# A change to a kernel

A Trainium2 kernel in Tile for eight cores. Each change is traced through the code before it is run; then its result is given, and at the end why.

## The inputs

From the reference program:

~~~python
kernel_name = 'mk_flamingo_gated_d1_seqx_r4_b92c81'
~~~

The reference program's inputs, by name, type and shape, before any split over the cores:

~~~text
x: bfloat16 [2, 1024, 256]
ctx_1024: bfloat16 [2, 77, 256]
g_xattn: bfloat16 [1]
g_ffn: bfloat16 [1]
L0_xattn_ln_gamma: bfloat16 [256]
L0_xattn_ln_beta: bfloat16 [256]
L0_xattn_w_q: bfloat16 [256, 1024]
L0_xattn_w_kv: bfloat16 [256, 2048]
L0_xattn_w_out: bfloat16 [1024, 256]
L0_xattn_b_out: bfloat16 [256]
L0_xattn_gate: bfloat16 [1]
L0_ffn_clip_x: bfloat16 [1]
L0_ffn_clip_down: bfloat16 [1]
L0_ffn_w_gate: bfloat16 [704, 256]
L0_ffn_w_up: bfloat16 [704, 256]
L0_ffn_w_down: bfloat16 [256, 704]
~~~

## The kernel

This version passes the check below.

~~~python
from concourse import mybir, bass
from concourse.libnrt import (
    PhysicalAddress,
    get_dma_mask_from_physical,
    logical_to_physical_core_id,
)
F32 = mybir.dt.float32
BF = mybir.dt.bfloat16
I16 = mybir.dt.int16
I8 = mybir.dt.int8
ALU = mybir.AluOpType
AF = mybir.ActivationFunctionType
X = mybir.AxisListType.X
EPS = 1e-5
ALL = ("core_a", "core_b", "hbm")
def input_shard_spec():
    return {
        "x": ("core_a", ("core_b", "hbm"), None),
        "ctx_1024": ("core_a", None, None),
        "L0_ffn_w_gate": (ALL, None),
        "L0_ffn_w_up": (ALL, None),
        "L0_ffn_w_down": (ALL, None),
    }
def kernel(tc, ins, outs):
    nc = tc.nc
    out = outs[0]
    V, S, G, T = nc.vector, nc.scalar, nc.gpsimd, nc.tensor
    groups = [list(range(8))]
    with (
        tc.sbuf_pool(name="sb", bufs=1) as sb,
        tc.psum_pool(name="ps", bufs=1) as ps,
        tc.manual_schedule(),
    ):
        def st(shape, dt, name):
            return sb.tile(shape, dt, name=name)
        def pt(bank, name, shape=[128, 512], dt=F32):
            return ps.tile(shape, dt, name=name, offset=bank * 2048)
        xt = [st([128, 256], BF, f"xt{t}") for t in range(2)]
        ctx = st([77, 256], BF, "ctxt")
        wk = [st([128, 2, 512], BF, f"wk{h}") for h in range(2)]
        wq = [st([128, 2, 512], BF, f"wq{h}") for h in range(2)]
        wvt = st([128, 2, 2, 512], BF, "wvt")
        wv = [wvt[:, h] for h in range(2)]
        wo = st([128, 8, 256], BF, "wo")
        bo = st([128, 256], BF, "bo")
        bo1 = st([128, 256], F32, "bo1")
        xb = [st([128, 256], BF, f"xb{t}") for t in range(2)]
        gb = st([128, 2, 2], BF, "gb")
        scl = st([128, 5], BF, "scl")
        gun = st([88, 2, 256], BF, "gun")
        dn = st([32, 704], BF, "dn")
        idf = st([128, 128], F32, "idf")
        idb = st([128, 128], BF, "idb")
        wrm = st([128, 256], BF, "wrm")
        GU = st([128, 4, 704], BF, "GU")
        WD = st([128, 7, 256], BF, "WD")
        gus = st([128, 4, 88], BF, "gus")
        wds = st([128, 7, 32], BF, "wds")
        ev1 = st([128, 16], F32, "ev1")
        ev2 = st([128, 8], F32, "ev2")
        full0 = st([128, 8, 256], BF, "full0")
        full = [full0[:], wvt[:].rearrange("p h c (r d) -> p (h c r) d", d=256)]
        nmx = [st([128, 2, 128], BF, f"nmx{g}") for g in range(2)]
        Va = [st([77, 8, 65], BF, f"Va{n}") for n in range(2)]
        epsb = st([128, 2], F32, "epsb")
        mone = st([128, 5], F32, "mone")
        tiny = st([128, 2], F32, "tiny")
        wps = [pt(1, "wps0", [128, 256])]
        def warm(n):
            for _ in range(n):
                T.matmul(wps[-1][:], lhsT=wrm[:, 0:128], rhs=wrm[:], start=True, stop=True)
        w_q = ins["L0_xattn_w_q"][:, :].rearrange("(c p) n -> p c n", p=128)
        w_kv = ins["L0_xattn_w_kv"][:, :].rearrange("(c p) n -> p c n", p=128)
        x_v = ins["x"][0].rearrange("(p t) d -> t p d", t=2)
        nc.sync.dma_start(out=xt[0][:], in_=x_v[0])
        nc.scalar.dma_start(out=xt[1][:], in_=x_v[1])
        nc.gpsimd.dma_start(out=ctx[:], in_=ins["ctx_1024"][0])
        first = wk[0][:]
        for dst, src in ((first, w_kv[:, :, 0:512]), (wv[0], w_kv[:, :, 1024:1536]), (wq[0][:], w_q[:, :, 0:512]),
                         (wq[1][:], w_q[:, :, 512:1024]), (wk[1][:], w_kv[:, :, 512:1024]), (wv[1], w_kv[:, :, 1536:2048])):
            nc.sync.dma_start(out=dst, in_=src)
            if dst is first:
                for k, nm in enumerate(("ln_gamma", "ln_beta")):
                    nc.sync.dma_start(out=gb[:, k], in_=ins["L0_xattn_" + nm][:].rearrange("(c p) -> p c", p=128))
        for k, nm in enumerate(("g_xattn", "L0_xattn_gate", "g_ffn", "L0_ffn_clip_x", "L0_ffn_clip_down")):
            nc.sync.dma_start(out=scl[:, k:k + 1], in_=ins[nm][:].partition_broadcast(128))
        nc.sync.dma_start(out=bo[:], in_=ins["L0_xattn_b_out"][:].partition_broadcast(128))
        nc.sync.dma_start(out=gun[:, 0], in_=ins["L0_ffn_w_gate"][:, :])
        nc.sync.dma_start(out=gun[:, 1], in_=ins["L0_ffn_w_up"][:, :])
        nc.sync.dma_start(out=wo[:], in_=ins["L0_xattn_w_out"][:, :].rearrange("(c p) n -> p c n", p=128))
        V.memset(wrm[:], 1.0)
        V.memset(tiny[:], 0.0)
        V.memset(epsb[:, 0:1], EPS)
        V.memset(epsb[:, 1:2], EPS * EPS)
        V.memset(mone[:], -1.0)
        G.memset(idb[:], 0.0)
        G.affine_select(out=idb[:], in_=idb[:], compare_op=ALU.not_equal, fill=1.0, base=0,
                        pattern=[[-1, 128]], channel_multiplier=1)
        for n in range(2):
            G.memset(Va[n][:, :, 64:65], 1.0)
        nc.gpsimd.dma_start(out=dn[:], in_=ins["L0_ffn_w_down"][:, :])
        G.tensor_copy(idf[:], idb[:])
        for g in range(2):
            V.memset(nmx[g][:], 0.0)
        V.memset(full0[:], 0.0)
        G.memset(wds[:, 5:7], 0.0)
        S.preload_act_table_set("natural_log_exp_and_others")
        warm(11)
        cp = pt(6, "cp", [128, 2, 80], BF)
        for c in range(2):
            T.transpose(cp[:, c, 0:77], ctx[:, c * 128:(c + 1) * 128], idb[0:77, 0:77])
        warm(2)
        cT = st([128, 2, 77], BF, "cT")
        sta = [st([128, 6], F32, f"sta{t}") for t in range(2)]
        mv = st([128, 2, 2], F32, "mv")
        lv = st([128, 2], F32, "lv")
        rs = st([128, 2], F32, "rs")
        xn = [st([128, 256], BF, f"xn{t}") for t in range(2)]
        for t in range(2):
            V.bn_stats(sta[t][:], xt[t][:])
        for t in range(2):
            V.bn_aggr(mv[:, t], sta[t][:])
        S.activation(lv[:], mv[:, :, 1], AF.Ln, scale=1.0 + EPS, bias=epsb[:, 1:2])
        S.activation(rs[:], lv[:], AF.Exp, scale=-0.5)
        V.tensor_copy(cT[:], cp[:, :, 0:77])
        kT = [st([128, 4, 77], BF, f"kT{g}") for g in range(2)]
        def k_half(g):
            kp = pt(g, f"kp{g}")
            for j in range(4):
                for c in range(2):
                    T.matmul(kp[:, j * 77:(j + 1) * 77], lhsT=wk[g][:, c, j * 128:(j + 1) * 128],
                             rhs=cT[:, c], start=(c == 0), stop=(c == 1))
            return kp
        def k_ev(g, kp):
            S.activation(kT[g][:].rearrange("p j k -> p (j k)"), kp[:, 0:308], AF.Copy, scale=0.125)
        kp0 = k_half(0)
        gbf = st([128, 2, 2], F32, "gbf")
        xp = [pt(2 + c, f"xp{c}", [128, 256], BF) for c in range(2)]
        am_w = st([88, 2], F32, "am_w")
        sw = st([88, 2], F32, "sw")
        iw = st([88, 2], F32, "iw")
        am_d = st([32, 1], F32, "am_d")
        sd = st([32, 1], F32, "sd")
        id_ = st([32, 1], F32, "id_")
        for t in range(2):
            V.tensor_scalar(xn[t][:], xt[t][:], mv[:, t, 0:1], rs[:, t:t + 1], op0=ALU.subtract, op1=ALU.mult)
        V.tensor_copy(gbf[:], gb[:])
        for w in range(2):
            T.matmul(wps[-1][:, 0:128], lhsT=wrm[:, 0:128], rhs=wrm[:, 0:128], start=True, stop=True)
        for t in range(2):
            for c in range(2):
                T.transpose(xp[c][:, t * 128:(t + 1) * 128], xn[t][:, c * 128:(c + 1) * 128], idb[:])
        Vp = [pt(7 - n, f"vp{n}") for n in range(1)]
        def v_mm(n, c, lo, hi, start, stop):
            T.matmul(Vp[n][0:77, lo:hi], lhsT=cT[:, c], rhs=wv[n][:, c, lo:hi], start=start, stop=stop)
        for c in range(2):
            v_mm(0, c, 0, 512, c == 0, c == 1)
        xT = [st([128, 256], BF, f"xT{c}") for c in range(2)]
        V.tensor_scalar(xT[0][:], xp[0][:], gbf[:, 0, 0:1], gbf[:, 1, 0:1], op0=ALU.mult, op1=ALU.add)
        S.activation(xT[1][:], xp[1][:], AF.Identity, scale=gbf[:, 0, 1:2], bias=gbf[:, 1, 1:2])
        k_ev(0, kp0)
        V.tensor_reduce(am_d[:], dn[:], axis=X, op=ALU.max, apply_absolute_value=True)
        qT = [st([128, 2, 256], BF, f"qT{q}") for q in range(4)]
        nmT = [st([128, 256], BF, f"nmT{g}") for g in range(2)]
        q0 = [st([128, 256], BF, f"q0{jj}") for jj in range(2)]
        def qv(u, jj):
            return q0[jj] if u == 0 else qT[u][:, jj]
        eT = [st([77, 2, 2, 256], BF, f"eT{u}") for u in range(4)]
        def q_mm(dst, q, jjs):
            for c in range(2):
                for n, jj in enumerate(jjs):
                    j = (q % 2) * 2 + jj
                    T.matmul(dst[:, n * 256:(n + 1) * 256], lhsT=wq[q // 2][:, c, j * 128:(j + 1) * 128], rhs=xT[c][:],
                             start=(c == 0 and n == 0), stop=(c == 1 and n == len(jjs) - 1))
        def q_unit(q, bank):
            qp = pt(bank, f"qp{q}")
            q_mm(qp, q, (0, 1))
            S.copy(qT[q][:].rearrange("p j k -> p (j k)"), qp[:])
        def s_mm(u, bank):
            sp = pt(bank, f"sp{u}", [128, 2, 512])
            for t in range(2):
                for jj in range(2):
                    for par in range(2):
                        lo, hi = par * 64, par * 64 + 64
                        o = (t * 2 + jj) * 77
                        T.matmul(sp[:, par, o:o + 77], lhsT=qv(u, jj)[lo:hi, t * 128:(t + 1) * 128],
                                 rhs=kT[u // 2][lo:hi, (u % 2) * 2 + jj], start=True, stop=True)
            return sp
        def s_max(u, sp):
            o = 2 * (u % 2)
            V.tensor_reduce(nmx[u // 2][:].rearrange("p t (b q) -> p b t q", b=2)[:, :, :, o:o + 2],
                            sp[:, :, 0:308].rearrange("p b (t j k) -> p b t j k", t=2, k=77), axis=X, op=ALU.max, negate=True)
        def nm_mm(n, bank):
            np_ = pt(bank, f"np{n}", [128, 256], BF)
            for t in range(2):
                T.transpose(np_[:, t * 128:(t + 1) * 128], nmx[n][:, t], idb[:])
            return np_
        def e_scores(u, bank):
            sp = pt(bank, f"ep{u}", [128, 2, 512])
            for jj in range(2):
                for par in range(2):
                    lo, hi = par * 64, par * 64 + 64
                    T.matmul(sp[0:77, par, jj * 256:(jj + 1) * 256], lhsT=kT[u // 2][lo:hi, (u % 2) * 2 + jj],
                             rhs=qv(u, jj)[lo:hi, :], start=(jj == 0), stop=False)
            return sp
        def e_exp(u, sp):
            for jj in range(2):
                for par in range(2):
                    lo, hi = par * 64, par * 64 + 64
                    r = lo + 2 * (u % 2) + jj
                    T.matmul(sp[0:77, par, jj * 256:(jj + 1) * 256], lhsT=idb[lo:hi, r:r + 1].to_broadcast([64, 77]),
                             rhs=nmT[u // 2][lo:hi, :], start=False, stop=(jj == 1))
        def e_act(u, sp):
            S.activation(eT[u][:].rearrange("p b j s -> p b (j s)"), sp[0:77], AF.Exp)
        ge = st([128, 5], F32, "ge")
        gr = st([128, 5], F32, "gr")
        th = st([128, 3], F32, "th")
        sg = st([128, 2], F32, "sg")
        c1 = st([128, 1], F32, "c1")
        for jj in range(2):
            qp = pt(4 + jj, f"qp0{jj}", [128, 256])
            q_mm(qp, 0, (jj,))
            (V.tensor_copy if jj else S.copy)(q0[jj][:], qp[:])
        guq = [st([88, 256], I8, f"guq{k}") for k in range(2)]
        gud = [st([88, 256], BF, f"gud{k}") for k in range(2)]
        ids = st([128, 128], F32, "ids")
        idg = st([128, 128], F32, "idg")
        idr = [st([128, 128], F32, f"idr{t}") for t in range(2)]
        dnq = st([32, 704], I8, "dnq")
        dnd = st([32, 704], BF, "dnd")
        q_unit(1, 6)
        q_unit(2, 0)
        V.tensor_copy(Va[0][:, :, 0:64], Vp[0][0:77, :].rearrange("p (h d) -> p h d", d=64))
        G.tensor_scalar(sd[:], am_d[:], 1.0 / 127.0, None, op0=ALU.mult)
        G.tensor_tensor(id_[:], sd[:], mone[0:32, 0:1], op=ALU.pow)
        G.tensor_scalar(dnq[:], dn[:], id_[:, 0:1], None, op0=ALU.mult)
        osb = [st([128, 2, 4, 64], BF, f"osb{u}") for u in range(4)]
        oT = [st([128, 2, 2, 128], BF, f"oT{u}") for u in range(3)]
        oT3 = [st([128, 2, 128], BF, f"oT3{t}") for t in range(2)]
        def av(u, bank):
            op = pt(bank, f"av{u}", [128, 2, 512])
            for t in range(2):
                for h in range(4):
                    T.matmul(op[:, t, h * 65:(h + 1) * 65], lhsT=eT[u][:, h % 2, h // 2, t * 128:(t + 1) * 128],
                             rhs=Va[u // 2][:, (u % 2) * 4 + h], start=True, stop=True)
            return op[:, :, 0:260].rearrange("p t (h e) -> p t h e", e=65)
        rec = [st([128, 2, 4], F32, f"rec{u}") for u in range(4)]
        def av_rec(u, ov):
            V.reciprocal(rec[u][:], ov[:, :, :, 64])
        def av_ev(u, ov):
            V.tensor_tensor(osb[u][:], ov[:, :, :, 0:64],
                            rec[u][:].unsqueeze(3).to_broadcast([128, 2, 4, 64]), op=ALU.mult)
        def o_t(u, bank):
            tp = pt(bank, f"tp{u}", [128, 2, 2, 128], BF)
            for t in range(2):
                for jj in range(2):
                    T.transpose(tp[:, t, jj], osb[u][:, t, 2 * jj:2 * jj + 2].rearrange("p h d -> p (h d)"), idb[:])
            return tp
        def o_ev(u, tp):
            if u == 0:
                V.tensor_scalar(oT[u][:], tp[:], c1[:, 0:1], None, op0=ALU.mult)
            elif u == 1:
                S.activation(oT[u][:], tp[:], AF.Copy, scale=c1[:, 0:1])
            elif u == 2:
                S.copy(oT[u][:], tp[:])
            else:
                for t in range(2):
                    S.copy(oT3[t][:], tp[:, t])
        def proj(u, t):
            for jj in range(2):
                T.matmul(yp[t][:, 0:256], lhsT=oT3[t][:, jj] if u == 3 else oT[u][:, t, jj], rhs=wo[:, 2 * u + jj],
                         start=False, stop=(u == 3 and jj == 1))
        def gu_t():
            gp = pt(1, "gp", [128, 4, 88], BF)
            for k in range(2):
                for c in range(2):
                    T.transpose(gp[:, 2 * k + c], gud[k][:, c * 128:(c + 1) * 128], idb[0:88, 0:88])
            S.copy(gus[:], gp[:])
        sp0 = s_mm(0, 2)
        s_max(0, sp0)
        k_ev(1, k_half(1))
        sp1 = s_mm(1, 4)
        s_max(1, sp1)
        q_unit(3, 6)
        sp2 = s_mm(2, 2)
        s_max(2, sp2)
        ep0 = e_scores(0, 0)
        np0 = nm_mm(0, 7)
        S.activation(ge[:, 0:3], scl[:, 0:3], AF.Exp, scale=2.0)
        S.activation(ge[:, 3:5], scl[:, 3:5], AF.Exp, scale=-1.0)
        S.copy(nmT[0][:], np0[:])
        G.tensor_scalar(ge[:], ge[:], 1.0, None, op0=ALU.add)
        G.tensor_tensor(gr[:, 0:3], ge[:, 0:3], mone[:, 0:3], op=ALU.pow)
        G.tensor_scalar(th[:], gr[:, 0:3], -2.0, 1.0, op0=ALU.mult, op1=ALU.add)
        G.tensor_tensor(c1[:], th[:, 0:1], th[:, 1:2], op=ALU.mult)
        G.tensor_scalar(bo1[:], bo[:], c1[:, 0:1], None, op0=ALU.mult)
        for t in range(2):
            G.tensor_tensor(xb[t][:], xt[t][:], bo1[:], op=ALU.add)
        sp3 = s_mm(3, 4)
        s_max(3, sp3)
        Vp.append(pt(6, "vp1"))
        v_mm(1, 0, 0, 512, True, False)
        e_exp(0, ep0)
        e_act(0, ep0)
        ep1 = e_scores(1, 2)
        e_exp(1, ep1)
        e_act(1, ep1)
        np2 = nm_mm(1, 7)
        V.tensor_copy(nmT[1][:], np2[:])
        v_mm(1, 1, 0, 512, False, True)
        S.activation(Va[1][:, :, 0:64], Vp[1][0:77, :].rearrange("p (h d) -> p h d", d=64), AF.Copy, scale=c1[0:77, 0:1])
        ep2 = e_scores(2, 4)
        e_exp(2, ep2)
        e_act(2, ep2)
        ov0 = av(0, 0)
        ov1 = av(1, 2)
        V.tensor_reduce(am_w[:], gun[:], axis=X, op=ALU.max, apply_absolute_value=True)
        av_rec(0, ov0)
        V.tensor_scalar(sw[:], am_w[:], 1.0 / 127.0, None, op0=ALU.mult)
        av_ev(0, ov0)
        av_rec(1, ov1)
        V.reciprocal(iw[:], sw[:])
        for k in range(2):
            G.tensor_scalar(guq[k][:], gun[:, k], iw[:, k:k + 1], None, op0=ALU.mult)
            G.tensor_scalar(gud[k][:], guq[k][:], sw[:, k:k + 1], None, op0=ALU.mult)
        ep3 = e_scores(3, 6)
        e_exp(3, ep3)
        e_act(3, ep3)
        av_ev(1, ov1)
        o_ev(0, o_t(0, 0))
        ov2 = av(2, 4)
        av_rec(2, ov2)
        av_ev(2, ov2)
        yp = [pt(2 + t, f"yp{t}") for t in range(2)]
        for t in range(2):
            T.matmul(yp[t][:, 0:256], lhsT=idb[:], rhs=xb[t][:], start=True, stop=False)
        o_ev(1, o_t(1, 1))
        ov3 = av(3, 6)
        av_rec(3, ov3)
        av_ev(3, ov3)
        for t in range(2):
            proj(0, t)
        o_ev(2, o_t(2, 4))
        wps.append(pt(5, "wps1", [128, 256]))
        for t in range(2):
            proj(1, t)
        o_ev(3, o_t(3, 0))
        V.reciprocal(gr[:, 3:5], ge[:, 3:5])
        V.tensor_scalar(sg[:], gr[:, 3:5], 1.0 / 127.0, None, op0=ALU.mult)
        V.tensor_scalar(idg[:], idf[:], sg[:, 0:1], None, op0=ALU.mult)
        V.tensor_scalar(ids[:], idf[:], sg[:, 1:2], None, op0=ALU.mult)
        V.tensor_scalar(dnd[:], dnq[:], sd[:, 0:1], None, op0=ALU.mult)
        for u in (2, 3):
            for t in range(2):
                proj(u, t)
        gu_t()
        warm(11)
        coll = tc.collective(replica_groups=groups, shared_outs=[GU[:], WD[:], ev1[:], ev2[:], full[0], full[1]], sems=6)
        cc = coll.__enter__()
        i0 = cc.remote_dma_broadcast_einops(GU[:], gus[:], remote_sem=cc.sems[0], repeat="R p a j -> S p a (R j)")
        stb = [st([128, 6], F32, f"stb{t}") for t in range(2)]
        mv2 = st([128, 2, 2], F32, "mvb")
        ve2 = st([128, 2], F32, "veb")
        rs2 = st([128, 2], F32, "rsb")
        nrs = st([128, 1], F32, "nrs")
        xc = [st([128, 256], F32, f"xc{t}") for t in range(2)]
        xn2 = [st([128, 256], F32, f"xnb{t}") for t in range(2)]
        ax = [st([128, 1], F32, f"ax{t}") for t in range(2)]
        x2 = [st([128, 256], F32, f"x2{t}") for t in range(2)]
        for t in range(2):
            V.bn_stats(stb[t][:], yp[t][:, 0:256])
        for t in range(2):
            V.bn_aggr(mv2[:, t], stb[t][:])
        S.activation(ve2[:], mv2[:, :, 1], AF.Ln, bias=epsb[:, 0:1])
        S.activation(rs2[:], ve2[:], AF.Exp, scale=-0.5)
        S.activation(xc[1][:], yp[1][:, 0:256], AF.Identity, scale=-1.0, bias=mv2[:, 1, 0:1])
        S.activation(idr[1][:], idg[:], AF.Copy, scale=rs2[:, 1:2])
        V.tensor_scalar(xc[0][:], yp[0][:, 0:256], mv2[:, 0, 0:1], None, op0=ALU.subtract)
        S.activation(xn2[0][:], xc[0][:], AF.Copy, scale=rs2[:, 0:1])
        V.tensor_reduce(ax[0][:], xc[0][:], axis=X, op=ALU.max, apply_absolute_value=True)
        V.tensor_scalar(idr[0][:], idg[:], rs2[:, 0:1], None, op0=ALU.mult)
        G.tensor_scalar(nrs[:], rs2[:, 1:2], -1.0, None, op0=ALU.mult)
        S.activation(xn2[1][:], xc[1][:], AF.Copy, scale=nrs[:, 0:1])
        S.activation(tiny[:, 1:2], tiny[:, 0:1], AF.Silu)
        V.tensor_reduce(ax[1][:], xc[1][:], axis=X, op=ALU.max, apply_absolute_value=True)
        x2p = [pt(c, f"x2p{c}") for c in range(2)]
        ap1 = [pt(b, f"ap1{b}", [128, 128], F32) for b in (6, 4)]
        for t in range(2):
            T.matmul(ap1[t][:], lhsT=ax[t][:].to_broadcast([128, 128]), rhs=idr[t][:], start=True, stop=True)
        for t in range(2):
            for c in range(2):
                T.transpose(x2p[c][:, t * 128:(t + 1) * 128], xn2[t][:, c * 128:(c + 1) * 128], idf[:])
        x2T = [st([128, 256], F32, f"x2T{c}") for c in range(2)]
        sm1 = st([128, 2], F32, "sm1")
        for t in range(2):
            V.tensor_reduce(sm1[:, t:t + 1], ap1[t][:], axis=X, op=ALU.max)
        for c in range(2):
            V.tensor_copy(x2T[c][:], x2p[c][:, 0:256])
        i2 = cc.remote_dma_broadcast_einops(ev1[:], sm1[:], remote_sem=cc.sems[2], repeat="R p f -> S p (R f)")
        dp = pt(7, "dp", [128, 6, 32], BF)
        for c in range(5):
            T.transpose(dp[:, c], dnd[:, c * 128:(c + 1) * 128], idb[0:32, 0:32])
        for b in range(2):
            T.transpose(dp[b * 64:(b + 1) * 64, 5], dnd[:, 640:704], idb[0:32, 0:32])
        cc.wait_inc(cc.sems[2], i2, acquire=[ev1[:]])
        sx = st([128, 1], F32, "sx")
        isx = st([128, 1], F32, "isx")
        V.tensor_reduce(sx[:], ev1[:], axis=X, op=ALU.max)
        V.reciprocal(isx[:], sx[:])
        cc.wait_inc(cc.sems[0], i0, acquire=[GU[:]])
        xqi = [st([128, 256], I16, f"xqi{c}") for c in range(2)]
        xq = [st([128, 256], BF, f"xq{c}") for c in range(2)]
        S.activation(xqi[1][:], x2T[1][:], AF.Copy, scale=isx[:, 0:1])
        S.copy(wds[:, 0:5], dp[:, 0:5])
        S.copy(wds[0:64, 5], dp[0:64, 5])
        S.copy(wds[64:128, 6], dp[64:128, 5])
        i1 = cc.remote_dma_broadcast_einops(WD[:], wds[:], remote_sem=cc.sems[1], repeat="R p a j -> S p a (R j)")
        V.tensor_scalar(xqi[0][:], x2T[0][:], isx[:, 0:1], 127.0, op0=ALU.mult, op1=ALU.min)
        V.tensor_scalar(xq[0][:], xqi[0][:], -128.0, None, op0=ALU.max)
        V.tensor_scalar(xq[1][:], xqi[1][:], 127.0, -128.0, op0=ALU.min, op1=ALU.max)
        sl = [st([128, 256], F32, f"sl{k}") for k in range(6)]
        hA = st([128, 4, 256], F32, "hA")
        hB = st([128, 2, 256], F32, "hB")
        amx = st([128, 5], F32, "amx")
        uc = [st([128, 256], F32, f"uc{i}") for i in range(2)]
        am2m = st([128, 1], F32, "am2m")
        ht = {0: hA[:, 0], 2: hA[:, 1], 4: hA[:, 2], 1: hB[:, 0], 3: hB[:, 1], 5: hA[:, 3, 0:128]}
        warm(7)
        def gate_up(dst, w, i):
            for c in range(2):
                if i < 5:
                    T.matmul(dst, lhsT=GU[:, 2 * w + c, i * 128:(i + 1) * 128], rhs=xq[c][:], start=(c == 0), stop=(c == 1))
                else:
                    for t in range(2):
                        T.matmul(dst[t * 64:(t + 1) * 64, :], lhsT=GU[:, 2 * w + c, 640:704],
                                 rhs=xq[c][:, t * 128:(t + 1) * 128], start=(c == 0), stop=(c == 1))
        def h_mul(i, up):
            V.tensor_tensor(ht[i], sl[i][:, 0:256] if i < 5 else sl[i][:, 0:128], up, op=ALU.mult)
        def h_pool(i, up):
            S.copy(uc[i // 2][:], up)
            G.tensor_tensor(ht[i], sl[i][:], uc[i // 2][:], op=ALU.mult)
        def h_max(i):
            V.tensor_reduce(amx[:, i:i + 1], ht[i], axis=X, op=ALU.max, apply_absolute_value=True)
        bank = {0: (0, 1), 1: (7, 6), 2: (0, 4), 3: (7, 5), 4: (0, 1), 5: (6, 4)}
        late = {0: (0,), 1: (), 2: (1, 2), 3: (), 4: (), 5: (3,)}
        for i in range(6):
            n = 256 if i < 5 else 128
            gp_ = pt(bank[i][0], f"hg{i}")
            gate_up(gp_[:, 0:n], 0, i)
            S.activation(sl[i][:, 0:n], gp_[:, 0:n], AF.Silu, scale=sx[:, 0:1])
            up = pt(bank[i][1], f"hu{i}")
            gate_up(up[:, 0:n], 1, i)
            (h_pool if i in (1, 3) else h_mul)(i, up[:, 0:n])
            for j in late[i]:
                h_max(j)
        V.tensor_reduce(amx[:, 4:5], hA[:, 2:4].rearrange("p a b -> p (a b)")[:, 0:384], axis=X, op=ALU.max, apply_absolute_value=True)
        for t in range(2):
            S.copy(x2[t][:], yp[t][:, 0:256])
        wps.append(pt(5, "wps2", [128, 256]))
        V.tensor_reduce(am2m[:], amx[:], axis=X, op=ALU.max)
        ap2 = pt(6, "ap2", [128, 128], F32)
        warm(6)
        T.matmul(ap2[:], lhsT=am2m[:].to_broadcast([128, 128]), rhs=ids[:], start=True, stop=True)
        sm2 = st([128, 1], F32, "sm2")
        V.tensor_reduce(sm2[:], ap2[:], axis=X, op=ALU.max)
        i3 = cc.remote_dma_broadcast_einops(ev2[:], sm2[:], remote_sem=cc.sems[3], repeat="R p f -> S p (R f)")
        cc.wait_inc(cc.sems[3], i3, acquire=[ev2[:]])
        cc.wait_inc(cc.sems[1], i1, acquire=[WD[:]])
        sh = st([128, 1], F32, "sh")
        ish = st([128, 1], F32, "ish")
        c2 = st([128, 1], F32, "c2")
        V.tensor_reduce(sh[:], ev2[:], axis=X, op=ALU.max)
        V.reciprocal(ish[:], sh[:])
        quant = {}
        def q_a(name, src, eng):
            shape = [128] + [n for n in src.shape[1:]]
            hi = st(shape, I16, f"hi{name}")
            quant[name] = [hi, st(shape, BF, f"hq{name}")]
            if eng is S:
                S.activation(hi[:], src, AF.Copy, scale=ish[:, 0:1])
            else:
                eng.tensor_scalar(hi[:], src, ish[:, 0:1], None, op0=ALU.mult)
        def q_b(name):
            hi, hq = quant[name]
            V.tensor_scalar(hq[:], hi[:], 127.0, -128.0, op0=ALU.min, op1=ALU.max)
        q_a("a0", hA[:, 0:2, 0:128], V)
        q_a("b0", hB[:, :, 0:128], S)
        q_a("e", hA[:, 3, 0:128], G)
        q_a("c0", hA[:, 2, 0:128], V)
        q_b("a0")
        q_b("c0")
        q_b("b0")
        q_b("e")
        q_a("a1", hA[:, 0:3, 128:256], S)
        q_a("b1", hB[:, :, 128:256], S)
        q_b("a1")
        G.tensor_scalar(c2[:], sh[:], sx[:, 0:1], th[:, 2:3], op0=ALU.mult, op1=ALU.mult)
        yps = [[pt(b, f"yps{b}") for b in bb] for bb in ((7, 4), (6, 0))]
        warm(10)
        ys = [st([128, 256], BF, f"ys{t}") for t in range(2)]
        def h_q(t, i):
            if i % 2:
                return quant[f"b{t}"][1][:, i // 2]
            if t or i < 4:
                return quant[f"a{t}"][1][:, i // 2]
            return quant["c0"][1][:]
        half = [(slice(0, 160), 160), (slice(160, 256), 96)]
        def down(t, h, ii, start, stop):
            cs, w = half[h]
            for n, i in enumerate(ii):
                if i == 5:
                    l, r = quant["e"][1][:], WD[:, 5 + t, cs]
                else:
                    l, r = h_q(t, i), WD[:, i, cs]
                T.matmul(yps[t][h][:, 0:w], lhsT=l, rhs=r, start=start and n == 0, stop=stop and n == len(ii) - 1)
        def out_(t, h):
            cs, w = half[h]
            V.scalar_tensor_tensor(ys[t][:, cs], yps[t][h][:, 0:w], c2[:, 0:1], x2[t][:, cs], op0=ALU.mult, op1=ALU.add)
        q_b("b1")
        down(0, 0, (0, 2, 4, 1, 3, 5), True, True)
        out_(0, 0)
        down(0, 1, (5, 0, 2, 4, 1, 3), True, True)
        out_(0, 1)
        down(1, 0, (0, 2, 4, 5, 1, 3), True, True)
        out_(1, 0)
        down(1, 1, (5, 0, 2, 4, 1, 3), True, True)
        out_(1, 1)
        for arm in tc.SwitchCoreId([mybir.EngineType.Pool], n=128):
            lg = arm.logical
            rank = lg % 8
            phys = lambda l: logical_to_physical_core_id(l, arm.node_id_4, trn_type="TRN2")
            dst = PhysicalAddress.from_phys(phys(lg - rank))
            mask = lambda r: get_dma_mask_from_physical(phys(lg - rank + r), dst.phys)
            for t in range(2):
                cc.remote_dma(full[t][:, rank], ys[t][:], remote_sem=cc.sems[4 + t], pid=dst.pnc, routing_id=dst.rid,
                              dma_engine_mask=mask(rank))
            if rank == 0:
                n = sum(bin(mask(r)).count("1") for r in range(8))
                for t in range(2):
                    cc.wait_inc(cc.sems[4 + t], n, acquire=[full[t]])
        coll.__exit__(None, None, None)
        ov = out[:, :, :].flatten().rearrange("(r p t d) -> t p r d", r=8, t=2, p=128)
        for t in range(2):
            nc.sync.dma_start(out=ov[t], in_=full[t])
~~~

## The check

Each version is built for the chip and then run in the instruction-level simulator with its race detector on. The run must end, and the outputs must be finite and agree with the reference within bounds. A version can fail by a data race, a semaphore race, a deadlock, NaN or inf, wrong values, a read of memory that it has not written, or a refusal by the build. The simulator fills memory that was never written with NaN and refuses most reads of bytes that still belong to an earlier tile. Tile gives a tile its slot at its first write; tiles of one tag take their slots in the order in which the code first writes them, while other ready work may be reordered; a deadlock over slots is found when the kernel is built.

## Change 1, to the kernel above

~~~diff
--- before.py
+++ after.py
@@ -257,9 +257,7 @@
                     T.transpose(tp[:, t, jj], osb[u][:, t, 2 * jj:2 * jj + 2].rearrange("p h d -> p (h d)"), idb[:])
             return tp
         def o_ev(u, tp):
-            if u == 0:
-                V.tensor_scalar(oT[u][:], tp[:], c1[:, 0:1], None, op0=ALU.mult)
-            elif u == 1:
+            if u < 2:
                 S.activation(oT[u][:], tp[:], AF.Copy, scale=c1[:, 0:1])
             elif u == 2:
                 S.copy(oT[u][:], tp[:])
@@ -308,28 +306,37 @@
         np2 = nm_mm(1, 7)
         V.tensor_copy(nmT[1][:], np2[:])
         v_mm(1, 1, 0, 512, False, True)
-        S.activation(Va[1][:, :, 0:64], Vp[1][0:77, :].rearrange("p (h d) -> p h d", d=64), AF.Copy, scale=c1[0:77, 0:1])
+        V.tensor_scalar(Va[1][:, :, 0:64], Vp[1][0:77, :].rearrange("p (h d) -> p h d", d=64), c1[0:77, 0:1], None, op0=ALU.mult)
         ep2 = e_scores(2, 4)
         e_exp(2, ep2)
         e_act(2, ep2)
         ov0 = av(0, 0)
         ov1 = av(1, 2)
-        V.tensor_reduce(am_w[:], gun[:], axis=X, op=ALU.max, apply_absolute_value=True)
+        def gu_max(k):
+            V.tensor_reduce(am_w[:, k:k + 1], gun[:, k], axis=X, op=ALU.max, apply_absolute_value=True)
+        def gu_sw(k):
+            V.tensor_scalar(sw[:, k:k + 1], am_w[:, k:k + 1], 1.0 / 127.0, None, op0=ALU.mult)
+        def gu_iw(k):
+            V.reciprocal(iw[:, k:k + 1], sw[:, k:k + 1])
+        gu_max(0)
         av_rec(0, ov0)
-        V.tensor_scalar(sw[:], am_w[:], 1.0 / 127.0, None, op0=ALU.mult)
+        gu_sw(0)
         av_ev(0, ov0)
+        gu_iw(0)
         av_rec(1, ov1)
-        V.reciprocal(iw[:], sw[:])
+        gu_max(1)
+        av_ev(1, ov1)
+        gu_sw(1)
         for k in range(2):
             G.tensor_scalar(guq[k][:], gun[:, k], iw[:, k:k + 1], None, op0=ALU.mult)
             G.tensor_scalar(gud[k][:], guq[k][:], sw[:, k:k + 1], None, op0=ALU.mult)
         ep3 = e_scores(3, 6)
         e_exp(3, ep3)
         e_act(3, ep3)
-        av_ev(1, ov1)
+        ov2 = av(2, 4)
         o_ev(0, o_t(0, 0))
-        ov2 = av(2, 4)
         av_rec(2, ov2)
+        gu_iw(1)
         av_ev(2, ov2)
         yp = [pt(2 + t, f"yp{t}") for t in range(2)]
         for t in range(2):
~~~

### Trace

**Step 1. The diff, hunk by hunk.**
- `o_ev`: `u == 0` moves from `V.tensor_scalar` to `S.activation(... AF.Copy, scale=c1[:, 0:1])`. It touches `oT[0]`, `tp0` (bank 0) and `c1`.
- `Va[1][:, :, 0:64]`: moves from `S.activation` to `V.tensor_scalar`. It touches `vp1` (bank 6), `c1[0:77, 0:1]` and `Va[1]`.
- New helpers `gu_max(k)`, `gu_sw(k)`, `gu_iw(k)` each handle one column of `am_w`, `sw`, `iw` (all `[88, 2]` F32) in place of one instruction over both columns.
- Their calls are spread out: `gu_max(0)`, `gu_sw(0)`, `gu_iw(0)`, `gu_max(1)`, `gu_sw(1)` before the GpSimd loop, and `gu_iw(1)` after `av_rec(2, ov2)`.
- `av_ev(1, ov1)` moves ahead of `gu_sw(1)`, reading banks 2 and 3.
- `ov2 = av(2, 4)` moves ahead of `o_ev(0, o_t(0, 0))`, touching banks 4, 5 and 0.
- No tile, semaphore, tag or pool size is added.

**Step 2. `o_ev(0)` on ScalarE.**
The operands are `tp0`, a BF tile in PSUM, and the scale `c1[:, 0:1]`, F32 `[128, 1]` in SBUF. The output is `oT[0]`, BF in SBUF. The Trainium skill's PSUM page lets ScalarE read any dtype from PSUM at element alignment, and a per-partition pointer scale is an ordinary ACTIVATE operand. The value `tp * c1` is the same.
Is `c1` written before? `G.tensor_tensor(c1[:], th[:, 0:1], th[:, 1:2], op=ALU.mult)` stands before `sp3 = s_mm(3, 4)`, so earlier in the code. Closed by that line.

**Step 3. `Va[1]` on VectorE.**
The source is `Vp[1][0:77, :]` in PSUM, the only tensor input from PSUM, and the pointer scalar `c1[0:77, 0:1]` starts at partition 0 in SBUF. The output `Va[1][:, :, 0:64]` is 77 partitions, 8 heads, 64 wide, which matches the source view `p (h d)` with 512 columns. `v_mm(1, 1, 0, 512, False, True)` ends the accumulation before it. Column 64 was set to 1.0 by `G.memset(Va[n][:, :, 64:65], 1.0)` and is not touched. The first reader is `av(2, 4)`, later in the code. Closed.

**Step 4. Bank reuse around the moved `av(2, 4)`.**
Does bank 4/5 still hold live data? The earlier tile is `ep2`, offset 4, two banks, last read by `e_act(2, ep2)`, which is written before. `av(2, 4)` also reads `eT[2]`, which that same activation writes, so its first matmul follows it in any case. Bank 0 for `tp0`: the earlier tile `ov0` covers banks 0 and 1, last read by `av_ev(0, ov0)`, and `o_t(0, 0)` reads `osb[0]`, which that instruction writes. Closed by the data dependency.

**Step 5. Bank reuse after the moved `av_ev(1, ov1)`.**
`ov1` covers banks 2 and 3 and `yp0`, `yp1` take those banks afterwards. The last read of `ov1` now comes earlier than before, while the yp matmuls stay where they were. `ep3` takes banks 6 and 7: `vp1` in bank 6 is last read by the new VectorE instruction of step 3 and `np2` in bank 7 by `V.tensor_copy(nmT[1][:], np2[:])`; both are written ahead of `e_scores(3, 6)`. Closed.

**Step 6. Can the new order cycle between queues?**
TensorE: `ov0`, `ov1`, `ep3`, `ov2`, `tp0`, yp, `tp1`, `ov3`. ScalarE: `e_act(2)`, `e_act(3)`, `o_ev(0)`, `o_ev(1)`. VectorE: `av_rec(0)`, `av_ev(0)`, `av_rec(1)`, `av_ev(1)`, `av_rec(2)`, `gu_iw(1)`, `av_ev(2)`. Each wait points to something earlier in the written order: `e_act(3)` on `e_exp(3)`, `ov2` on `e_act(2)`, `o_ev(0)` on `tp0`, `tp0` on `av_ev(0)`. No edge points backwards, so no cycle forms.

**Step 7. The split weight scales, by hand.**
Column 0: `gu_max(0)` writes `am_w[:, 0:1]` from `gun[:, 0]`, a `[88, 256]` slice reduced along X to `[88, 1]`. `gu_sw(0)` writes `sw[:, 0:1]`, and `gu_iw(0)` writes `iw[:, 0:1]`. All three precede the loop.
Column 1: `gu_max(1)` writes `am_w[:, 1:2]`, `gu_sw(1)` writes `sw[:, 1:2]`. Then comes the loop:
`G.tensor_scalar(guq[k][:], gun[:, k], iw[:, k:k + 1], None, op0=ALU.mult)`.
- Trip k = 0 reads `iw[:, 0:1]`, written by `gu_iw(0)`. `gud[0]` reads `sw[:, 0:1]`, also written.
- Trip k = 1, the last, reads `iw[:, 1:2]`.

Who has written `iw[:, 1:2]` by then? The old `V.reciprocal(iw[:], sw[:])` covered both columns, and it is removed. The only remaining writer of that column is `gu_iw(1)`, called after `av_rec(2, ov2)`, below the loop.

**Step 8. Might dependency tracking put the write first?**
Dependencies follow the order in which the instructions are traced. The read of `iw[:, 1:2]` is traced first and `gu_iw(1)` later, so the pair is a write after a read: the reciprocal is held behind the GpSimd read. The body is under `tc.manual_schedule()`, and nothing printed names a reverse edge. Is there an older value that could serve? `iw = st([88, 2], F32, "iw")` is its own tile in a `bufs=1` pool, with no memset and no earlier write to column 1. The four bytes per partition on 88 partitions at column 1 are therefore never written when the GpSimd instruction reads them.

**Step 9. What the bad read feeds.**
`guq[1]` takes `gun[:, 1]` times the unwritten scalar, then `gud[1]`, then `gu_t()` and `gus`, and the broadcast into `GU`, so every core's up projection would be affected. The simulator's fill is NaN, and a write into I8 follows; whatever that cast gives, the read of the unwritten column comes first.

**Step 10. Race or unwritten read?**
The read and `gu_iw(1)` touch the same bytes on different engines, but the tracked write-after-read dependency orders them. A data race therefore does not follow from the code. The fault is the content of the bytes.

**Step 11. Weighing.**
The engine swaps, bank moves and queue order close. One fault remains and is certain on every schedule: trip k = 1 of the GpSimd loop reads `iw[:, 1:2]` before its sole writer `gu_iw(1)`. The forecast is a failure met as a read of never-written memory; NaN further along is the second candidate, as the consequence of the same read.

Verdict before the run: it reads memory that it has not written, or goes out of bounds (chance of passing: 2 in 100).

### Result

The version read memory that it had not written, or went out of bounds.

~~~text
concourse.bass_interp.WorkerFailure: Worker process crashed during simulation: 1 (exit code 1), 2 (exit code 1), 3 (exit code 1), 4 (exit code 1), 5 (exit code 1), 6 (exit code 1), 7 (exit code 1), 8 (exit code 1)
Worker 1 raised RuntimeError: Attempt to read data for sbuf tensor iw_222 (id: 53) accessed memory that's uninitialized
(The other workers' errors are in this exception's `raised`, and on stderr.)
~~~

## Trying a fix

Steps 7 and 8 found this fault. The message's `iw_222` is the tile `iw`: trip k = 1 of the GpSimd loop reads `iw[:, 1:2]`, whose only writer `gu_iw(1)` stands below the loop. A repair has to put that writer after `gu_sw(1)` and ahead of the loop.

~~~diff
--- before.py
+++ after.py
@@ -328,4 +328,5 @@
         av_ev(1, ov1)
         gu_sw(1)
+        gu_iw(1)
         for k in range(2):
             G.tensor_scalar(guq[k][:], gun[:, k], iw[:, k:k + 1], None, op0=ALU.mult)
@@ -337,5 +338,4 @@
         o_ev(0, o_t(0, 0))
         av_rec(2, ov2)
-        gu_iw(1)
         av_ev(2, ov2)
         yp = [pt(2 + t, f"yp{t}") for t in range(2)]
~~~

Both columns of `am_w`, `sw` and `iw` are then written before the loop reads them, and the later GpSimd reads wait on them. The reciprocal only moves up on VectorE behind `gu_sw(1)`, so no wait turns backwards, and no tile or bank changes. What remains is a second fault that the crash hid, in the engine swaps or the moved `av(2, 4)`; steps 2 to 6 close those, so a pass is likely. Chance of passing: 93 in 100.

The patched version passed the check.

The pass confirms that the unwritten column was the only fault the check met; the patched version was not run on a chip. The patch cures it and gives up only the late place of `gu_iw(1)`. "A repair has to put that writer after `gu_sw(1)` and ahead of the loop" is too strong: the writer could stay below `av_rec(2, ov2)` if trip k = 1 moved below it.

## Why change 1 failed

The rule comes from the code and the message: a tracked read takes the bytes as earlier traced instructions left them, and a later write can only follow it. Before the change, `V.reciprocal(iw[:], sw[:])` filled both columns ahead of the loop and so protected both trips.

By the code a chip would be harmed too (not run): the up weights would be scaled by leftover SBUF bytes and sent to every core through `gus` into `GU`.

The trace in hindsight. The deciding steps that hold are 7 and 8. The result bears out step 10's choice of an unwritten read over a race. Step 8's account of dependency direction leaned on how accesses are tracked, with the workings of `tc.manual_schedule()` not printed; the message agrees with it. The engine swaps of steps 2 and 3 and the moves of steps 4 to 6 stay in the patched version, which passed.

To carry over. When one instruction over several columns is split into per-column instructions and these are spread out, check for each instruction that reads, in every trip of a loop and outside loops, that the writer of each column it reads is traced before it.
